# A change to a kernel

A Trainium2 kernel in Tile. Each change is traced through the code before it is run; then its result is given, and at the end why.

## The inputs

The reference program's inputs, by name, type and shape:

~~~text
x: float32 [6250, 128]
src: int32 [200000]
dst: int32 [200000]
edge_attr_128: float32 [200000, 128]
L0_gnn_W: float32 [128, 384]
L0_gnn_b: float32 [128]
L1_gnn_W1_l: float32 [128, 128]
L1_gnn_b1: float32 [128]
L1_gnn_W1_r: float32 [128, 128]
L1_gnn_W2_l: float32 [128, 128]
L1_gnn_b2: float32 [128]
L1_gnn_W2_r: float32 [128, 128]
~~~

## The kernel

This version passes the check below. Parts that the changes do not touch are left out, as marked.

~~~python
from contextlib import ExitStack
import concourse.bass as bass
import concourse.tile as tile
from concourse import mybir
from concourse._compat import with_exitstack
from concourse.expressions import smin
from concourse.masks import make_identity
F32 = mybir.dt.float32
F16 = mybir.dt.float16
BF16 = mybir.dt.bfloat16
F32R = mybir.dt.float32r
I32 = mybir.dt.int32
I16 = mybir.dt.int16
U8 = mybir.dt.uint8
# ... lines 15 to 18 left out
IN_ORDER = mybir.DependencyInfo(mybir.DependencyClass.NoSync, mybir.DependencyReason.DATA)
P = 128
D = 128
U = 8
EG = P * U
FBW = 448
CH = 4
PAD = 1 << 20
EPS = 1e-5
# ... lines 28 to 38 stand in the diff
RUN = 14
XB = 4
TAIL = 64
AHEAD = 2
FIRSTS = 4
HALF = 256
REGIONS = (
# ... lines 46 to 64 left out
def kernel_body(ctx: ExitStack, tc: tile.TileContext, x, srcl, dstl, edge, w0t, b0, w1l, b1, w1r, w2l, b2, w2r, out):
    nc = tc.nc
    N = x.shape[0]
    E = edge.shape[0]
    NB = -(-N // P)
    NP = NB * P
    NJ = -(-NB // NC3)
    G = srcl.shape[1] // U
    GU = G * U
    NR = len(REGIONS)
# ... lines 75 to 82 stand in the diff
        if i * RUN < GC:
            regions.append((i * RUN, min((i + 1) * RUN, GC) if i + 1 < NR else GC) + reg)
    stretches = []
    for g0, g1, *reg in regions:
        for g in range(g0, g1, reg[2]):
# ... lines 88 to 94 stand in the diff
    EARLY = NS - 6
# ... lines 96 to 110 stand in the diff
    begin_of = {place[k][0]: slot_of[k] for k in reversed(order)}
    unit_d = dram.tile([GU + 2], F32, name="unit_d")
    at_d = dram.tile([GU], F32, name="at_d")
    limits_d = dram.tile([3, NR], F32, name="limits_d")
    x1_d = dram.tile([NP, D], F32, name="x1_d")
    gen = ctx.enter_context(tc.tile_pool(name="gen", bufs=1))
    trip_i = gen.tile([1, 1], I32, name="trip_i")
    fast = ExitStack()
    const = fast.enter_context(tc.tile_pool(name="const", bufs=1))
    small = fast.enter_context(tc.tile_pool(name="small", bufs=4))
    work = fast.enter_context(tc.tile_pool(name="work", bufs=2))
    keep = fast.enter_context(tc.tile_pool(name="keep", bufs=1))
    ident = const.tile([P, P], F32, name="ident")
    w_sb = [const.tile([P, 2 * D], F32, name=f"w{i}_sb") for i in range(3)]
    we_sb = const.tile([P, D], F32, name="we_sb")
    b_sb = [const.tile([P, D], F32, name=f"b{i}_sb") for i in range(3)]
    eps = const.tile([P, 1], F32, name="eps")
# ... lines 128 to 134 stand in the diff
    c_early = keep.tile([P, P, NJ], I32, name="c_early")
    build = ExitStack()
    lists = build.enter_context(tc.tile_pool(name="lists", bufs=1))
    p_e = lists.tile([P, GC, U, 2], F16, name="p_e")
    q_e = lists.tile([P, GC, U, 2], F16, name="q_e")
    w_e = lists.tile([P, GC, U, 2], I16, name="w_e")
    rel = lists.tile([P, G, U], F16, name="rel")
    at_i = lists.tile([1, places], I32, name="at_i")
# ... lines 143 to 150 stand in the diff
    setup = ExitStack()
    once = setup.enter_context(tc.tile_pool(name="setup", bufs=1))
    spsum = setup.enter_context(tc.tile_pool(name="spsum", bufs=1, space=bass.MemoryType.PSUM))
    unit = once.tile([1, G, U], F32, name="unit")
    at = once.tile([1, G, U], F32, name="at")
    room = once.tile([1, G, U], F32, name="room")
    far = once.tile([P, GU], F32, name="far")
    starts, seam, most = (once.tile([1, NS], F32, name=name) for name in ("starts", "seam", "most"))
    q_n = once.tile([P, GU], F16, name="q_n")
    p_n = once.tile([P, GU], F16, name="p_n")
    w_n = once.tile([P, GU], F16, name="w_n")
    shift = once.tile([P, EG + U], F16, name="shift")
    dst_i = once.tile([P, GU], I32, name="dst_i")
    src_i = once.tile([P, GU], I32, name="src_i")
    b_i = once.tile([P, GU], I32, name="b_i")
    j_i = once.tile([P, GU], I32, name="j_i")
# ... lines 167 to 172 left out
    for g0, g1, n, w, k, sw, win in regions:
# ... lines 174 to 183 left out
    for key, t in [*pick.items(), *pick_l.items()]:
# ... lines 185 to 193 left out
        whole = -(-unused // (P * n)) if key[1] == 0 else 0
        empty = -(-unused // (P * n))
        if key[1] == 0:
            nc.gpsimd.affine_select(
                out=t3, in_=t3, compare_op=ALU.is_equal, fill=0.0, base=0, pattern=[[e, P // e], [0, e]], channel_multiplier=-1
            )
            nc.gpsimd.memset(t3[:, :empty, :], 0.0)
        else:
            nc.gpsimd.affine_select(
                out=t3, in_=t3, compare_op=ALU.is_equal, fill=0.0, base=pad_p, pattern=[[0, P // e], [0, e]], channel_multiplier=-1
            )
            if empty < P // e:
                nc.gpsimd.memset(t3[:, empty:, :], 0.0)
    nc.gpsimd.memset(shift, 0.0)
    nc.gpsimd.affine_select(
# ... lines 209 to 214 stand in the diff
    for i, (wl, wr) in enumerate(((w1l, w1r), (w2l, w2r))):
        nc.scalar.dma_start(w_sb[i + 1][:, :D], wl)
        nc.scalar.dma_start(w_sb[i + 1][:, D:], wr)
    for i, b in enumerate((b0, b1, b2)):
        nc.scalar.dma_start(b_sb[i], bass.AP(tensor=b.tensor, offset=b.offset, ap=[[0, P], [1, D]]))
    by_u = lambda t: t.rearrange("p (u g) -> p g u", u=U)
    by_g = lambda t: t.rearrange("p (g u) -> p g u", u=U)
# ... lines 222 to 225 left out
    nc.vector.tensor_scalar(j_i, b_i, 171.0, None, op0=ALU.mult)
    nc.vector.tensor_scalar(j_i, j_i, 9, None, op0=ALU.arith_shift_right)
    nc.vector.scalar_tensor_tensor(by_u(w_n), by_g(j_i), -float(NC3), by_g(b_i), op0=ALU.mult, op1=ALU.add)
    d3 = dst_f.rearrange("p (g u) -> p g u", u=U)
    picked = spsum.tile([P, 2, 512], F32, name="picked")
    def firsts(k, g0, g1, n):
        full = min(g1, G - 1) if unused else g1
        if full > g0:
            nc.tensor.matmul(picked[:, k, g0:full], pick[n], d3[:, g0:full, 0], start=True, stop=True)
        if full < g1:
            nc.tensor.matmul(picked[:, k, full:g1], pick_l[n, 0], d3[:, full:g1, 0], start=True, stop=False)
            nc.tensor.matmul(picked[:, k, full:g1], pick_l[n, 1], d3[:, full:g1, pad_u], start=False, stop=True)
    runs = []
    for g0, g1, n in [r[:3] for r in regions]:
        if runs and runs[-1][2] == n:
            runs[-1] = (runs[-1][0], g1, n)
        else:
            runs.append((g0, g1, n))
    for g0, g1, n in runs:
        firsts(0, g0, g1, n)
    firsts(1, 0, G, U)
    nc.gpsimd.memset(eps, EPS)
    nc.vector.tensor_copy(first, picked[:, :, :G])
    lined = spsum.tile([1, U, 256], F32, name="lined")
    for t in range(U):
        nc.tensor.matmul(lined[:, t, :G], ident[:, 16 * t : 16 * t + 1], first[:, 0, :], start=True, stop=True)
    for k in range(0, U, 2):
        nc.scalar.copy(unit[:, :, k : k + 2].rearrange("o g t -> o t g"), lined[:, k : k + 2, :G])
    def from_first(to, k):
        nc.vector.tensor_tensor(
            to.rearrange("p (g u) -> p g u", u=U),
            d3,
            first[:, k, :].unsqueeze(2).to_broadcast([P, G, U]),
            op=ALU.subtract,
        )
    from_first(far, 0)
    nc.vector.scalar_tensor_tensor(far, far, float(NJ), j_i, op0=ALU.mult, op1=ALU.add)
    nc.vector.tensor_scalar(by_u(q_n), far.rearrange("p (g u) -> p g u", u=U), NONE, None, op0=ALU.min)
    for z, lay in ((p_n, p_e), (q_n, q_e), (w_n, w_e)):
        for s0 in range(0, U, 2):
            pt = spsum.tile([P, 2, 256], F32, name="pt", bufs=2)
# ... lines 267 to 272 left out
            to = lay[:, :, s0 : s0 + 2, :].rearrange("p g s t -> p s g t")
# ... lines 274 to 279 left out
    nc.vector.tensor_scalar(rel.rearrange("p g u -> p (g u)"), far, NONE, None, op0=ALU.min)
    si = 0
    while si < NS:
        g0, k = stretches[si][:2]
# ... lines 284 to 286 left out
        units = unit[:, g0 : g0 + m * k].rearrange("o (m j) u -> o m (j u)", j=k)
        nc.vector.tensor_copy(starts[:, si : si + m], units[:, :, 0])
        if si == 0:
            nc.vector.memset(starts[:, 0:1], 0.0)
        nc.vector.tensor_tensor(
            at[:, g0 : g0 + m * k].rearrange("o (m j) u -> o m (j u)", j=k),
            units,
            starts[:, si : si + m].unsqueeze(2).to_broadcast([1, m, k * U]),
            op=ALU.subtract,
# ... lines 296 to 302 stand in the diff
            flat(room)[:, g0 * U : g1 * U : n],
            0.0,
            float(NJ),
            op0=ALU.max,
            op1=ALU.mult,
        )
    for g, ng, n, w, k, sw, win in stretches[-2:]:
        nc.vector.tensor_scalar(at[:, g : g + ng], at[:, g : g + ng], float(regions[-1][5] - sw), None, op0=ALU.add)
    nc.vector.tensor_copy(first_i, unit[:, :, 0])
    nc.vector.memset(seam[:, 0:1], 0.0)
    nc.vector.tensor_tensor(seam[:, 1:], starts[:, 1:], starts[:, : NS - 1], op=ALU.subtract)
# ... lines 314 to 320 stand in the diff
    nc.sync.dma_start(unit_d[1 : GU + 1].unsqueeze(0), flat(unit))
    for end, u in ((0, 0), (GU + 1, GU - 1)):
        nc.sync.dma_start(unit_d[end : end + 1].unsqueeze(0), flat(unit)[:, u : u + 1])
    nc.sync.dma_start(at_d.unsqueeze(0), flat(at))
    nc.vector.memset(bad, 0.0)
    nc.vector.memset(worse, 0.0)
    nc.vector.tensor_scalar(
        bad[:, 1:2], starts[:, NS - 1 : NS], -1.0, float(NC * P - TAIL), op0=ALU.mult, op1=ALU.add
# ... lines 329 to 334 stand in the diff
        return normed_to_rows(xt, deviations(moments(xt)))
    def moments(xt):
        st = small.tile([P, 6], F32, name="st")
        nc.vector.bn_stats(st, xt)
        mv = small.tile([P, 2], F32, name="mv")
        nc.vector.bn_aggr(mv, st)
        return mv
    def deviations(mv):
        rstd = small.tile([P, 2], F32, name="rstd")
        nc.scalar.activation(rstd[:, 0:1], mv[:, 1:2], AF.Sqrt, bias=eps, scale=1.0)
        return mv, rstd
    def normed_to_rows(xt, pair):
        mv, rstd = pair
        nc.vector.reciprocal(rstd[:, 0:1], rstd[:, 0:1])
        nc.vector.scalar_tensor_tensor(rstd[:, 1:2], mv[:, 0:1], -1.0, rstd[:, 0:1], op0=ALU.mult, op1=ALU.mult)
# ... lines 350 to 373 stand in the diff
        nc.sync.dma_start(xt[:n, :], x[b * P : b * P + n, :])
        return xt
    edges = build.enter_context(tc.tile_pool(name="edges", bufs=5))
    zeroed = build.enter_context(tc.tile_pool(name="zeroed", bufs=1))
    rings = build.enter_context(tc.tile_pool(name="rings", bufs=1))
    hots = build.enter_context(tc.tile_pool(name="hots", bufs=3))
    HP = U * WINMAX + P - WINMAX
    HP += HP % 2
    padded = [zeroed.tile([P, HP], F32, name=f"hot{i}") for i in range(3)]
    ring_of = {}
    for i in (1, 2, 3, 4):
        if i == 1:
            end_ring = rings.tile([P, ENDS[1] * NJ], I32, name="end_ring")
        else:
            ring_of[(NS - i) % 3] = rings.tile([P, SWMAX * NJ], I32, name=f"ring{i}")
    for t in [ring_of[0], *padded, ring_of[1], ring_of[2], end_ring]:
        nc.gpsimd.memset(t.bitcast(F32), 0.0)
    bpsum = build.enter_context(tc.tile_pool(name="bpsum", bufs=2, space=bass.MemoryType.PSUM))
# ... lines 392 to 395 left out
    def group_values(ap, engine, most):
        _, values = nc.values_load_multi_w_load_instructions(
# ... lines 398 to 400 left out
    def onehots(to, index, n, m):
        nc.vector.tensor_tensor(
            to.rearrange("p t (c two) -> p t c two", two=2),
            iota[:, :m].rearrange("p (c two) -> p c two", two=2).unsqueeze(1).to_broadcast([P, n, m // 2, 2]),
            index.unsqueeze(2).to_broadcast([P, n, m // 2, 2]),
            op=ALU.is_equal,
        )
    def weigh(hot, g, m):
        pairs = hot.rearrange("p t (c two) -> p t c two", two=2)
        nc.vector.tensor_tensor(
            pairs, pairs, w_e[:, g].bitcast(BF16).unsqueeze(2).to_broadcast([P, U, m // 2, 2]), op=ALU.mult
        )
    def carries():
# ... lines 414 to 421 stand in the diff
            nc.vector.tensor_tensor(
                carry[:, 1 + i * half : 1 + (i + 1) * half],
                flat_q[:, T1 - 1 + i * half : T1 - 1 + (i + 1) * half],
                pu[:, :half].unsqueeze(2).to_broadcast([P, half, 2]),
                op=ALU.subtract,
            )
            if i == 0:
                nc.vector.tensor_tensor(
                    carry[:, 0:1],
                    flat_q[:, T1 - 2 : T1 - 1],
# ... lines 432 to 437 stand in the diff
        e = edges.tile([P, U, D], F32, name="edge_t")
        at_e = min(g * EG, E - EG)
        nc.sync.dma_start(e, edge[at_e : at_e + EG, :].rearrange("(p u) f -> p u f", u=U))
        hot = padded[g % len(padded)]
        nc.vector.tensor_tensor(
            hot[:, : U * win].rearrange("p (u w) -> p u w", w=win),
            iota[:, :win].unsqueeze(1).to_broadcast([P, U, win]),
            rel[:, g, :].unsqueeze(2).to_broadcast([P, U, win]),
            op=ALU.is_equal,
        )
        ps = bpsum.tile([P, 512], F32, name="pe", bufs=2)
        for u in range(U):
            behind = yield
            mm = nc.tensor.matmul(ps[:, :P], e[:, u, :], hot[:, u * win : u * win + P], start=u == 0, stop=u == U - 1)
            if behind is not None:
                tc.add_manual_dep(mm.ins, behind.name, IN_ORDER, reason="in turn with the counts")
        if g % FIRSTS == 0:
            bases[:] = group_values(first_i[0:1, g : min(g + FIRSTS, G)], ET.DVE, N - 1)
        to = aggE[:, bass.ds(bases[g % FIRSTS], win)]
# ... lines 457 to 475 left out
    def load_chunk(i):
        if i * XB >= NB:
            return
        xc = edges.tile([P, XB, D], F32, name="x_c", bufs=2)
        b0, b1 = i * XB, min((i + 1) * XB, NB)
        whole = b1 if last == P or b1 < NB else b1 - 1
        if whole < b1:
            nc.gpsimd.memset(xc[:, whole - b0, :], 0.0)
            nc.sync.dma_start(xc[:last, whole - b0, :], x[whole * P :, :])
        if whole > b0:
            nc.sync.dma_start(xc[:, : whole - b0, :], x[b0 * P : whole * P, :].rearrange("(b p) f -> p b f", p=P))
        chunks[i] = xc
    def first_layer(b):
        if b % XB == 1:
# ... lines 490 to 496 stand in the diff
    before = None
    counted = None
    writes = []
    block = 0
    for i in range(2):
        load_chunk(i)
    for si, (g0, ng, n, w, k, sw, win) in enumerate(stretches):
        nq = NJ * w
        ring = ring_of[si % 3] if si < NS - 1 else end_ring
        wide_write = sw if si < NS - 1 else TAIL
        if before is not None and n > 1:
            v = value(seam_i[0:1, si : si + 1], ET.Pool, (SWMAX - 1) * NJ)
            nc.gpsimd.tensor_copy(ring[:, :NJ], before[:, bass.ds(v, NJ)])
# ... lines 510 to 515 stand in the diff
            sq = hots.tile([P, U, NQ + NQ % 2], BF16, name="sq")
            onehots(sq[:, :, :even], q_e[:, g], U, even)
            if nq < P and n > 1:
                weigh(sq[:, :, :even], g, even)
            else:
                weigh(sp, g, P)
            here = at_i[0:1, place_of(g) : place_of(g) + U // n]
            if n > 1:
                to_put = group_values(here, ET.Activation, (sw - w) * NJ)
                to_add = group_values(here, ET.Pool, (sw - w) * NJ)
            elif g == g0:
                of_stretch = at_i[0:1, place_of(g) : place_of(g) + ng * U]
                to_put = group_values(of_stretch, ET.Activation, (sw - w) * NJ)
# ... lines 529 to 537 left out
            for j in range(0, len(live), 2):
                units = live[j : j + 2]
                pu = bpsum.tile([P, 2 * HALF], F32, name="pu", bufs=6)
                for i, t0 in enumerate(units):
                    for t in range(t0, t0 + n):
                        mm = nc.tensor.matmul(
# ... lines 544 to 549 left out
                    if n == 1:
                        slot = t0 + 1 if t0 != live[0] else 1
                        for j0, (sp_b, t) in enumerate(last_tiles):
                            mm = nc.tensor.matmul(
# ... lines 554 to 565 left out
                for i, t0 in enumerate(units):
# ... lines 567 to 569 left out
                    to = ring[:, bass.ds(to_add[t0 // n], NJ)]
                    add = nc.gpsimd.tensor_tensor(to, to, fore[:, i, :], op=ALU.add)
# ... lines 572 to 581 left out
            if g % 3 == 1 and block < NB:
                writes.append(first_layer(block))
# ... lines 584 to 586 left out
        else:
            begin = value(first_i[0:1, g0 : g0 + 1], ET.Pool, N - 1) * NJ
        write = nc.gpsimd.dma_start(counts_d[:, bass.ds(begin, wide_write * NJ)], ring[:, : wide_write * NJ])
        if si >= EARLY:
            tc.declare_no_dep(write.ins, group="early", reason="it begins behind the first block, or all is computed again")
            tc.add_to_no_dep_group("behind", write.ins)
        if si == EARLY - 1:
            tc.add_to_no_dep_group("early", load_counts(nc.gpsimd, c_early, 0).ins)
        before = ring
    assert block == NB and summed == GU and not writes
# ... lines 597 to 609 stand in the diff
            return
# ... lines 611 to 628 stand in the diff
        kind, p0, p1, engine = PIECES[q]
# ... lines 630 to 635 stand in the diff
        else:
            two = c4[:, 2 * p0 : 2 * p1, :, 2].rearrange("p (j two) d -> p j d two", two=2)
        wide[i, q] = t
        return copy(t[:, : p1 - p0], two)
    def split(g, on_pool=False):
        k0, k1 = g * SPLIT, min((g + 1) * SPLIT, NB)
        high = terms[:, k0:k1, :D]
        above = nc.scalar.copy(high, feats[:, k0:k1, :])
        engine = nc.gpsimd if on_pool else nc.vector
        below = engine.tensor_tensor(
            terms[:, k0:k1, D : 2 * D], feats[:, k0:k1, :], high.bitcast(F32), op=ALU.subtract
        )
        return above, below
# ... lines 649 to 655 stand in the diff
        at_t, at_w = ((40, 44) if begins else (38, 44)) if to_last == 1 else ((24, 32) if begins else (20, 28))
        dense = hT = None
# ... lines 658 to 663 stand in the diff
                next(chain, None)
                widen(i + 1, 3)
                widen(i + 1, 4)
                next(chain, None)
                fetch_own(i + 2)
                fetch_x(i + 2)
            for q, (to, piece) in enumerate(((i + 1, 5), (i + 2, 0), (i + 2, 1), (i + 2, 2))):
                if s == begin_of[q + 1]:
                    if q == 0:
# ... lines 673 to 678 stand in the diff
                if s == at_t:
                    hT, mm = transposed(h, psum.tile([P, P], F32, name="pt"))
# ... lines 681 to 687 stand in the diff
                tc.add_manual_dep(mm.ins, dense.ins.name, IN_ORDER, reason="when its operand should be there")
# ... lines 689 to 697 stand in the diff
        chains[i] = after(i)
# ... lines 699 to 706 stand in the diff
        y = work.tile([P, D], F32, name="y", bufs=3)
        nc.vector.tensor_reduce(y, ps[:, : NK * D].rearrange("p (k f) -> p f k", k=NK), AX.X, ALU.add)
        if layer == 0:
# ... lines 710 to 738 stand in the diff
            tests.append(all_right())
        elif at > 2:
            next(tests[1], None)
        xt = xts.pop(i)
        nc.vector.scalar_tensor_tensor(xt, y, 0.0, xt, op0=ALU.max, op1=ALU.add)
# ... lines 744 to 755 stand in the diff
        nexts = aggE[:, 2 * GU : 3 * GU].bitcast(I32)
        later(nc.gpsimd.memset(nexts[P - 32 :, GU - U :], PAD))
        later(nc.gpsimd.dma_start(nexts[: P - 1, :], dstl[1:, :]))
        later(nc.gpsimd.dma_start(nexts[P - 1 :, : GU - U], dstl[0:1, U:]))
        if unused:
            first_of_last = bass.AP(
                tensor=dstl.tensor, offset=dstl.offset + pad_p * GU + (G - 1) * U, ap=[[0, 1], [1, 1]]
            )
            later(nc.gpsimd.dma_start(nexts[P - 1 :, GU - 2 * U : GU - 2 * U + 1], first_of_last))
        RU = RUN * U
        assert NR * RU == GU
        rows = late.tile([NR, 5, RU], F32, name="rows")
        for i in range(3):
            later(nc.gpsimd.dma_start(rows[:, i], unit_d[i : i + GU].rearrange("(r e) -> r e", e=RU)))
        later(nc.gpsimd.dma_start(rows[:, 3], at_d.rearrange("(r e) -> r e", e=RU)))
# ... lines 771 to 779 left out
        for i, (g0, g1, n, w, k, sw, win) in enumerate(regions):
# ... lines 781 to 793 left out
        if unused:
            tail = dst[:, GU - U :]
# ... lines 796 to 803 left out
        wide = small.tile([P, NR], F32, name="wide", bufs=1)
# ... lines 805 to 841 left out
    def all_right():
# ... lines 843 to 846 left out
        for k, op in ((0, ALU.max), (1, ALU.add)):
            pf = psum.tile([P, P], F32, name="pf", tag="pt")
            nc.tensor.transpose(pf[:1, :], highest[:, k : k + 1], ident)
            nc.vector.tensor_reduce(bad[:, 4 + k : 5 + k], pf[:1, :], AX.X, op)
        nc.vector.tensor_scalar(bad[:, 5:6], bad[:, 5:6], float(E), None, op0=ALU.not_equal)
        nc.vector.tensor_scalar(bad, bad, 0.5, None, op0=ALU.is_gt)
        again = small.tile([1, 1], F32, name="again")
        nc.vector.tensor_reduce(again, bad, AX.X, ALU.max)
        again_i = small.tile([1, 1], I32, name="again_i")
        nc.vector.tensor_copy(again_i, again)
        yield
        again_d = dram.tile([1, 1], I32, name="again_d")
        nc.sync.dma_start(again_d, again_i)
        nc.sync.dma_start(trip_i, again_d)
    def highest_count(c):
        tops = c.bitcast(U8).rearrange("p d (j b) -> p (d j) b", b=4)[:, :, 3]
# ... lines 863 to 878 stand in the diff
        fetch_x(i)
    turns = {}
    def in_turn(engine, to):
        if engine in turns:
            tc.add_manual_dep(to.ins, turns[engine], IN_ORDER, reason="in the order in which TensorE asks for them")
        turns[engine] = to.ins.name
    for kind, q in FIRST_STEPS:
        if kind == "split":
            above, below = split(q)
            in_turn("ACT", above)
# ... lines 889 to 896 stand in the diff
        neighbours(i)
# ... lines 898 to 903 stand in the diff
        general(tc, tables, x, srcl, dstl, edge, w0t, b0, w1l, b1, w1r, w2l, b2, w2r, out)
def general(tc, tables, x, srcl, dstl, edge, w0t, b0, w1l, b1, w1r, w2l, b2, w2r, out):
    nc = tc.nc
    N = x.shape[0]
    E = edge.shape[0]
    NB = -(-N // P)
    NP = NB * P
    G = srcl.shape[1] // U
    NFB = -(-NP // FBW)
    NW = max(NP, NFB * FBW)
    chunks = [(c, min(CH, NB - c)) for c in range(0, NB, CH)]
    last = N - (NB - 1) * P
    with ExitStack() as ctx:
        const = ctx.enter_context(tc.tile_pool(name="gconst", bufs=1))
        keep = ctx.enter_context(tc.tile_pool(name="gkeep", bufs=1))
        small = ctx.enter_context(tc.tile_pool(name="gsmall", bufs=3))
        work = ctx.enter_context(tc.tile_pool(name="gwork", bufs=2))
        psum = ctx.enter_context(tc.tile_pool(name="gpsum", bufs=2, space=bass.MemoryType.PSUM))
        edges = ctx.enter_context(tc.tile_pool(name="gedges", bufs=2))
        hots = ctx.enter_context(tc.tile_pool(name="ghots", bufs=2))
        x_sb = keep.tile([P, NB, D], F32, name="x_sb")
        hT = keep.tile([P, NP], F32, name="hT_all")
        aggS = keep.tile([P, NW], F32, name="aggS")
        aggE = keep.tile([P, NW], F32, name="aggE_all")
# ... lines 928 to 938 left out
        ident = const.tile([P, P], F32, name="gident")
# ... lines 940 to 944 left out
        iota = const.tile([P, FBW], F32, name="giota")
        nc.gpsimd.iota(iota, pattern=[[1, FBW]], base=1, channel_multiplier=0, allow_small_or_imprecise_dtypes=True)
# ... lines 947 to 957 left out
        def keep_rows(h, c, n, table):
            nc.scalar.dma_start(table[c * P : (c + n) * P, :].rearrange("(b p) f -> p b f", p=P), h[:, :n, :])
            pt = psum.tile([P, CH * P], F32, name="gpt", tag="pt")
# ... lines 961 to 994 left out
        def sums(table, first):
            with tc.For_i(0, G, 1) as g:
                idx = small.tile([P, U], I32, name="idx")
                nc.vector.tensor_copy(idx, src_sb[:, bass.ds(g * U, U)])
                at = small.tile([P, U], F32, name="gat")
                nc.vector.tensor_copy(at, rel[:, bass.ds(g * U, U)])
                m = edges.tile([P, U, D], F32, name="msg", tag="msg")
                for u in range(U):
                    nc.gpsimd.indirect_dma_start(
                        out=m[:, u, :],
                        out_offset=None,
                        in_=table[:, :],
                        in_offset=bass.IndirectOffsetOnAxis(ap=idx[:, u : u + 1], axis=0),
# ... lines 1008 to 1015 left out
                for k in range(NFB):
# ... lines 1017 to 1020 left out
                    for u in range(U):
                        hot = hots.tile([P, FBW], F32, name="hotk", tag="hot")
# ... lines 1023 to 1027 left out
                    for acc, ps in [(a, q) for (_, a, _), q in zip(msgs, pss)] + ([(deg, pd)] if first else []):
                        to = acc[:, k * FBW : (k + 1) * FBW]
# ... lines 1030 to 1033 left out
        for c, n in chunks:
            at = slice(c * P, (c + n) * P)
# ... lines 1036 to 1046 left out
        def sage(c, n, wl, wr, bias):
            at = slice(c * P, (c + n) * P)
# ... lines 1049 to 1059 left out
        for c, n in chunks:
            add_relu(c, n, sage(c, n, "w2l", "w2r", "b2"))
            full = n if c + n < NB or last == P else n - 1
# ... lines 1063 to 1068 left out
def kernel(x, src, dst, edge_attr_128, L0_gnn_W, L0_gnn_b, L1_gnn_W1_l, L1_gnn_b1, L1_gnn_W1_r, L1_gnn_W2_l, L1_gnn_b2, L1_gnn_W2_r):
# ... lines 1070 to 1076 left out
    at = starts[:, None] + np.arange(EG)
# ... lines 1078 to 1106 left out
~~~

## The check

Each version is built for the chip and then run in the instruction-level simulator with its race detector on. The run must end, and the outputs must be finite and agree with the reference within bounds. A version can fail by a data race, a semaphore race, a deadlock, NaN or inf, wrong values, a read of memory that it has not written, or a refusal by the build. The simulator fills memory that was never written with NaN and refuses most reads of bytes that still belong to an earlier tile. Tile gives a tile its slot at its first write; tiles of one tag take their slots in the order in which the code first writes them, while other ready work may be reordered; a deadlock over slots is found when the kernel is built.

## Change 1, to the kernel above

~~~diff
--- before.py
+++ after.py
@@ -28,11 +28,19 @@
 NK = 2
 NC3 = 3
 PIECES = (("pair", 0, 4, 1), ("pair", 4, 8, 0), ("pair", 8, 12, 1), ("pair", 12, 17, 1), ("third", 0, 4, 0), ("third", 4, 8, 1))
+GC = 184
+GT = 183
+LISTS = ((1466, 1484), (1483, 1501), (1499, 1518), (1517, 1535), (1533, 1550), (1549, 1563))
+BT = 3
+ROWS = 3
+TESTS = 12
+AT_ROWS, AT_SUMS, AT_CHAIN = 28, 24, 25
+FROM = 4
 FIRST_STEPS = (
     (0, 0), ("split", 0), ("split", 1), ("split", 2), (0, 1), (0, 2), (0, 3), ("split", 3), ("split", 4), (0, 4), (0, 5),
     ("split", 5), ("split", 6), (1, 0), (1, 1), (1, 2),
 )
-WIDE = 5
+WIDE = 4
 WIDES = (5, 6)
 SPLIT = 8
 NONE = 2047.0
@@ -75,8 +83,14 @@
     last = N - (NB - 1) * P
     unused = G * EG - E
     assert unused % U == 0
-    GC = G
-    NC = NB
+    NT = len(LISTS)
+    NC = NB - NT
+    NX = G - GT
+    live_in_last = U - unused // P
+    NE = sum(t1 - t0 for t0, t1 in LISTS)
+    NL = (NX - 1) * U + live_in_last
+    assert LISTS[-1][1] == GT * U + NL and LISTS[0][0] > GT * U
+    CU = GC * U
     win_of = lambda g: REGIONS[min(g // RUN, NR - 1)][4]
     regions = []
     for i, reg in enumerate(REGIONS):
@@ -88,7 +102,7 @@
             stretches.append((g, min(reg[2], g1 - g), *reg))
     size_of = [n for _, ng, n, *_ in stretches for _ in range(ng)]
     place_of = lambda g: sum(U // n for n in size_of[:g])
-    places = place_of(G)
+    places = place_of(GC)
     g, ng, *reg = stretches.pop()
     stretches += [(g, ng - 1, *reg[:3], ENDS[0], reg[4]), (g + ng - 1, 1, *reg[:3], ENDS[1], reg[4])]
     NS = len(stretches)
@@ -96,15 +110,19 @@
     dram = ctx.enter_context(tc.tile_pool(name="dram", bufs=1, space=bass.MemoryType.DRAM))
     counts_d = dram.tile([P, (NP + SWMAX) * NJ], I32, name="counts_d")
     r_d = [dram.tile([NP, D], F32, name=f"r{i}_d") for i in range(3)]
+    rows_d = [dram.tile([NP, D], F32, name=f"rows{i}_d") for i in range(3)]
     TW = NK * D + 2
     assert NB == NC3 * (NJ - 1) + 1 and NJ % 2 == 1
     place = {}
     for q, (kind, p0, p1, _) in enumerate(PIECES):
+        these = {}
         for p in range(p0, p1):
             for two in range(2):
                 k = NC3 * p + two if kind == "pair" else NC3 * (2 * p + two) + 2
                 if k < NB:
-                    place[k] = (q, p - p0, two)
+                    these[k] = (q, p - p0, two)
+        for k in sorted(these, key=lambda k: k < NC):
+            place[k] = these[k]
     order = list(place)
     assert sorted(order) == list(range(NB))
     slot_of = {k: s for s, k in enumerate(order)}
@@ -128,7 +146,10 @@
     rdeg = const.tile([P, NB], F32, name="rdeg")
     deg = const.tile([P, NB], F32, name="deg")
     worse = const.tile([P, 8], F32, name="worse")
-    bad = const.tile([1, 8], F32, name="bad")
+    bad = const.tile([1, 8 + 2 * NT + 1], F32, name="bad")
+    slot_e = const.tile([P, NE], F16, name="slot_e")
+    row_i = const.tile([P, NL], I32, name="row_i")
+    iota_p = const.tile([P, P], F16, name="iota_p")
     first = const.tile([P, 2, G], F32, name="first")
     feats = keep.tile([P, NB, D], F32, name="feats")
     aggE = keep.tile([P, NP + WINMAX], F32, name="aggE")
@@ -143,8 +164,9 @@
     first_i = lists.tile([1, G], I32, name="first_i")
     G1 = next(g for g, _, n, *_ in stretches if n == 1)
     T1 = G1 * U
-    carry = lists.tile([P, GU - T1 + 1, 2], F16, name="carry")
-    steps = lists.tile([1, GU - T1], F32, name="steps")
+    carry = lists.tile([P, CU - T1 + 1, 2], F16, name="carry")
+    steps = lists.tile([1, CU - T1], F32, name="steps")
+    listed = lists.tile([U * NX, 2, P], F32, name="listed")
     seam_i = lists.tile([1, NS], I32, name="seam_i")
     NQ = max(w for _, _, _, w, *_ in regions) * NJ
     iota = lists.tile([P, NQ + NQ % 2], F16, name="iota")
@@ -209,6 +231,7 @@
         out=shift, in_=shift, compare_op=ALU.not_equal, fill=1.0, base=-(U - 1), pattern=[[1, EG + U]], channel_multiplier=-U
     )
     nc.gpsimd.iota(iota, pattern=[[1, NQ + NQ % 2]], base=0, channel_multiplier=0, allow_small_or_imprecise_dtypes=True)
+    nc.gpsimd.iota(iota_p, pattern=[[1, P]], base=0, channel_multiplier=0, allow_small_or_imprecise_dtypes=True)
     nc.scalar.dma_start(w_sb[0][:, :D], w0t[D : 2 * D, :])
     nc.scalar.dma_start(w_sb[0][:, D:], w0t[:D, :])
     nc.scalar.dma_start(we_sb, w0t[2 * D :, :])
@@ -242,7 +265,7 @@
         else:
             runs.append((g0, g1, n))
     for g0, g1, n in runs:
-        firsts(0, g0, g1, n)
+        firsts(0, g0, g1 if g1 < GC else G, n)
     firsts(1, 0, G, U)
     nc.gpsimd.memset(eps, EPS)
     nc.vector.tensor_copy(first, picked[:, :, :G])
@@ -296,7 +319,8 @@
         )
         si += m
     flat = lambda t: t.rearrange("o g u -> o (g u)")
-    nc.vector.tensor_tensor(room, at, room, op=ALU.min)
+    nc.vector.memset(at[:, GC:], 0.0)
+    nc.vector.tensor_tensor(room[:, :GC], at[:, :GC], room[:, :GC], op=ALU.min)
     for g0, g1, n in runs:
         nc.vector.tensor_scalar(
             at_i[:, place_of(g0) : place_of(g1 - 1) + U // n],
@@ -314,7 +338,7 @@
     nc.vector.tensor_tensor(seam[:, 1:], seam[:, 1:], most[:, : NS - 1], op=ALU.min)
     nc.vector.tensor_scalar(seam, seam, 0.0, float(NJ), op0=ALU.max, op1=ALU.mult)
     nc.vector.tensor_copy(seam_i, seam)
-    nc.vector.tensor_tensor(steps, flat(unit)[:, T1:], flat(unit)[:, T1 - 1 : GU - 1], op=ALU.subtract)
+    nc.vector.tensor_tensor(steps, flat(unit)[:, T1:CU], flat(unit)[:, T1 - 1 : CU - 1], op=ALU.subtract)
     nc.vector.tensor_scalar(
         steps, steps, float(max(r[3] for r in regions)), float(NJ), op0=ALU.min, op1=ALU.mult
     )
@@ -329,6 +353,16 @@
     )
     nc.vector.tensor_scalar(
         bad[:, 3:4], starts[:, EARLY : EARLY + 1], -1.0, float((max(order[:AHEAD]) + 1) * P), op0=ALU.mult, op1=ALU.add
+    )
+    for j, (t0, t1) in enumerate(LISTS):
+        b = NC + j
+        nc.vector.tensor_scalar(bad[:, 8 + j : 9 + j], flat(unit)[:, t0 : t0 + 1], float(1 - b * P), None, op0=ALU.add)
+        if j + 1 < NT:
+            nc.vector.tensor_scalar(
+                bad[:, 8 + NT + j : 9 + NT + j], flat(unit)[:, t1 : t1 + 1], -1.0, float((b + 1) * P), op0=ALU.mult, op1=ALU.add
+            )
+    nc.vector.tensor_scalar(
+        bad[:, 7 + 2 * NT : 8 + 2 * NT], unit[:, GC, 0:1], -1.0, float(NC * P), op0=ALU.mult, op1=ALU.add
     )
     setup.close()
     def normed(xt):
@@ -350,24 +384,27 @@
         h = work.tile([P, D], F32, name="h")
         nc.scalar.activation(h, xt, AF.Relu, bias=rstd[:, 1:2], scale=rstd[:, 0:1])
         return h
-    def products(layer, b, h, pt, pz, queue):
+    def products(layer, b, h, pt, pz):
         hT, _ = transposed(h, pt)
-        _, write = times_weights(layer, b, hT, pz, queue)
+        _, write = times_weights(layer, b, hT, pz)
         return write
     def transposed(h, pt):
         mm = nc.tensor.transpose(pt, h, ident)
         hT = work.tile([P, P], F32, name="hT")
         nc.scalar.copy(hT, pt)
         return hT, mm
-    def times_weights(layer, b, hT, pz, queue):
+    def times_weights(layer, b, hT, pz):
         at = slice(b * P, (b + 1) * P)
         mm = nc.tensor.matmul(pz, hT, w_sb[layer], start=True, stop=True)
         nc.scalar.copy(feats[:, slot_of[b], :], pz[:, :D])
         r = work.tile([P, D], F32, name="r", bufs=3)
         nc.vector.tensor_tensor(r, pz[:, D:], b_sb[layer], op=ALU.add)
-        return mm, lambda: queue.dma_start(r_d[layer][at, :], r)
+        def write():
+            nc.scalar.dma_start(rows_d[layer][at, :], feats[:, slot_of[b], :])
+            nc.sync.dma_start(r_d[layer][at, :], r)
+        return mm, write
     def load_x(b):
-        xt = work.tile([P, D], F32, name="xt", bufs=4)
+        xt = work.tile([P, D], F32, name="xt", bufs=5)
         n = P if b + 1 < NB else last
         if n < P:
             nc.gpsimd.memset(xt, 0.0)
@@ -414,8 +451,8 @@
         ones = small.tile([1, P], F32, name="ones", bufs=1)
         nc.vector.memset(ones, 1.0)
         flat_q = q_e.rearrange("p g u two -> p (g u) two")
-        half = (GU - T1) // 2
-        assert half <= 512 and 2 * half == GU - T1
+        half = (CU - T1) // 2
+        assert half <= 512 and 2 * half == CU - T1
         for i in range(2):
             pu = bpsum.tile([P, 2 * HALF], F32, name="pu", bufs=6)
             nc.tensor.matmul(pu[:, :half], ones, steps[:, i * half : (i + 1) * half], start=True, stop=True)
@@ -432,6 +469,27 @@
                     pu[:, 0:1].unsqueeze(2).to_broadcast([P, 1, 2]),
                     op=ALU.subtract,
                 )
+    def list_load(s):
+        for k, a in enumerate((srcl, dstl)):
+            at_s = bass.AP(tensor=a.tensor, offset=a.offset + P // U * s * GU + GT * U, ap=[[U, NX], [GU, P // U], [1, U]])
+            nc.sync.dma_start(listed.bitcast(I32)[s * NX : (s + 1) * NX, k].rearrange("g (a u) -> g a u", u=U), at_s)
+    def list_rows():
+        nc.vector.tensor_copy(listed, listed.bitcast(I32))
+        pu = bpsum.tile([P, 2 * HALF], F32, name="pu", bufs=6)
+        for k in range(2):
+            nc.tensor.transpose(pu[:, k * HALF : k * HALF + U * NX], listed[:, k], ident[: U * NX, : U * NX])
+        by_s = lambda k: pu[:, k * HALF : k * HALF + U * NX].rearrange("p (s g) -> p g s", g=NX)
+        slot = small.tile([P, NL], F32, name="slot", bufs=1)
+        full = (NX - 1) * U
+        for to, k in ((row_i, 0), (slot, 1)):
+            nc.vector.tensor_copy(to[:, :full].rearrange("p (g s) -> p g s", s=U), by_s(k)[:, : NX - 1, :])
+            nc.vector.tensor_copy(to[:, full:], by_s(k)[:, NX - 1, U - live_in_last :])
+        e = 0
+        for j, (t0, t1) in enumerate(LISTS):
+            nc.vector.tensor_scalar(
+                slot_e[:, e : e + t1 - t0], slot[:, t0 - GT * U : t1 - GT * U], -float((NC + j) * P), NONE, op0=ALU.add, op1=ALU.min
+            )
+            e += t1 - t0
     bases = []
     def edge_sums(g):
         win = win_of(g)
@@ -490,7 +548,7 @@
             load_chunk(b // XB + 1)
         h = normed(chunks[b // XB][:, b % XB, :])
         pu = bpsum.tile([P, 2 * HALF], F32, name="pu", bufs=6)
-        return products(0, b, h, pu[:, :P], pu[:, P : P + 2 * D], nc.sync)
+        return products(0, b, h, pu[:, :P], pu[:, P : P + 2 * D])
     share = lambda n: {4: 1.0, 2: 1.1, 1: 1.1}[n]
     shares = sum(share(n) * ng for _, ng, n, *_ in stretches)
     spent = 0.0
@@ -510,6 +568,10 @@
         for g in range(g0, g0 + ng):
             if g == RUN:
                 carries()
+            if RUN < g <= RUN + U:
+                list_load(g - RUN - 1)
+            if g == 2 * RUN:
+                list_rows()
             sp = hots.tile([P, U, P], BF16, name="sp")
             onehots(sp, p_e[:, g], U, P)
             even = nq + nq % 2
@@ -597,13 +659,18 @@
     build.close()
     late = fast.enter_context(tc.tile_pool(name="late", bufs=1, reuse_waits="tile"))
     terms = late.tile([P, NB, TW], F32R, name="terms")
-    loads = fast.enter_context(tc.tile_pool(name="loads", bufs=3, reuse_waits="tile"))
+    loads = fast.enter_context(tc.tile_pool(name="loads", bufs=2, reuse_waits="tile"))
     wides = [
         fast.enter_context(tc.tile_pool(name=f"wides{i}", bufs=n, reuse_waits="tile")) for i, n in enumerate(WIDES)
     ]
+    tail = fast.enter_context(tc.tile_pool(name="tail", bufs=2, reuse_waits="tile"))
+    tws = [tail.tile([P, BT, TW], F32R, name=f"tw{i}", bufs=1) for i in range(2)]
     psum = fast.enter_context(tc.tile_pool(name="psum", bufs=2, space=bass.MemoryType.PSUM))
     nc.vector.memset(terms[:, :, NK * D :].bitcast(F32), 1.0)
-    blocks = [(layer, b) for layer in range(3) for b in order]
+    for tw in tws:
+        nc.vector.memset(tw[:, :, NK * D :].bitcast(F32), 1.0)
+    dense_order = [b for b in order if b < NC]
+    blocks = [(layer, b) for layer in range(3) for b in dense_order]
     loaded, wide, own, sums, chains, waiting = {}, {}, {}, {}, {}, []
     def fetch(i):
         if i >= len(blocks):
@@ -611,18 +678,20 @@
         if i == 0:
             loaded[i] = c_early
             return
-        c = loads.tile([P, P, NJ], I32, name="c")
+        c = loads.tile([P, P, NJ], I32, name="c") if i % 3 else c_early
         load = load_counts(nc.sync, c, blocks[i][1])
         if i < AHEAD:
             tc.declare_no_dep(load.ins, group="behind", reason="they begin behind these blocks, or all is computed again")
         loaded[i] = c
     def fetch_own(i):
-        if i >= len(blocks):
+        if isinstance(i, int) and i >= len(blocks):
             return
-        layer, b = blocks[i]
-        r = work.tile([P, D], F32, name="own", bufs=3)
+        layer, b = block_of(i)
+        r = work.tile([P, D], F32, name="own", bufs=4)
         nc.sync.dma_start(r, r_d[layer][b * P : (b + 1) * P, :])
         own[i] = r
+    def block_of(i):
+        return blocks[i] if isinstance(i, int) else i
     def widen(i, q):
         if i >= len(blocks):
             return
@@ -630,6 +699,10 @@
         turn = (i * len(PIECES) + q) % sum(WIDES)
         t = wides[turn < WIDES[1]].tile([P, WIDE, P, 2], F32R, name="wide")
         copy = nc.vector.tensor_copy if engine else nc.scalar.copy
+        if p1 - p0 > WIDE:
+            alone[i] = tail.tile([P, P], F32R, name="alone")
+            copy(alone[i], loaded[i].bitcast(U8).rearrange("p d (j b) -> p j d b", b=4)[:, p1 - 1, :, 0])
+            p1 -= 1
         c4 = loaded[i].bitcast(U8).rearrange("p d (j b) -> p j d b", b=4)
         if kind == "pair":
             two = c4[:, p0:p1, :, :2]
@@ -649,7 +722,7 @@
     NG = -(-NB // SPLIT)
     def neighbours(i):
         layer, b = blocks[i]
-        begins, ends = b == order[0], b == order[-1]
+        begins, ends = b == dense_order[0], b == dense_order[-1]
         ps = psum.tile([P, 512], F32, name="ps", bufs=3)
         m = NK * D + 2 * (layer == 0)
         to_last = waiting_for(i - 1)
@@ -658,6 +731,10 @@
         chain = chains.pop(i - 1, iter(()))
         turn = ends and layer < 2
         for s, k in enumerate(order):
+            for event in events.pop((i, s), ()):
+                mm = event()
+                if mm is not None and dense is not None:
+                    tc.add_manual_dep(mm.ins, dense.ins.name, IN_ORDER, reason="in its turn among the dense products")
             if turn and s and s % SPLIT == 0 and s // SPLIT < NG - 1:
                 split(s // SPLIT - 1, on_pool=s // SPLIT % 2 == 0)
             if s == 0:
@@ -673,6 +750,8 @@
                         next(chain, None)
                     widen(to, piece)
                     if q == 0:
+                        if i + 1 == 2 * NC:
+                            highest_count(loaded[i + 1])
                         fetch(i + 4)
             if waiting and s in (at_t, at_w):
                 to, b_w, h = waiting[0]
@@ -681,7 +760,7 @@
                 else:
                     waiting.pop()
                     pz = psum.tile([P, 2 * D], F32, name="pz")
-                    mm, write = times_weights(to, b_w, hT, pz, nc.gpsimd)
+                    mm, write = times_weights(to, b_w, hT, pz)
                     write()
                     if begins:
                         split(NG - 1)
@@ -689,9 +768,8 @@
             if layer == 0 and s == 1:
                 nc.tensor.matmul(ps[:, :D], aggE[:, b * P : (b + 1) * P], we_sb, start=False, stop=False)
             q, p, two = place[k]
-            dense = nc.tensor.matmul(
-                ps[:, :m], wide[i, q][:, p, :, two], terms[:, s, :m], start=s == 0, stop=s == NB - 1
-            )
+            counts = wide[i, q][:, p, :, two] if p < WIDE else alone[i]
+            dense = nc.tensor.matmul(ps[:, :m], counts, terms[:, s, :m], start=s == 0, stop=s == NB - 1)
         if turn:
             split(NG - 2, on_pool=True)
         sums[i] = ps
@@ -699,8 +777,8 @@
     def waiting_for(i):
         return 1 + blocks[i][0] if i >= 0 else 0
     def after(i):
-        layer, b = blocks[i]
-        at = i % NB
+        layer, b = block_of(i)
+        at = i % NC if isinstance(i, int) else -1
         ps, r = sums.pop(i), own.pop(i)
         if layer == 0:
             nc.vector.tensor_copy(deg[:, b : b + 1], ps[:, NK * D : NK * D + 1])
@@ -710,29 +788,27 @@
             xt = xts.pop(i)
             nc.vector.tensor_tensor(y, y, r, op=ALU.add)
             nc.vector.scalar_tensor_tensor(xt, y, 0.0, xt, op0=ALU.max, op1=ALU.add)
-            kept[0] = nc.gpsimd.dma_start(x1_d[b * P : (b + 1) * P, :], xt)
+            nc.sync.dma_start(x1_d[b * P : (b + 1) * P, :], xt)
             mv = moments(xt)
             yield
             pair = deviations(mv)
             yield
-            next_layer(1, b, normed_to_rows(xt, pair))
-            if at == NB - 1:
+            next_layer(1, b, normed_to_rows(xt, pair), at < 0)
+            if at == NC - 1:
                 nc.vector.tensor_scalar(rdeg, deg, 1.0, None, op0=ALU.max)
                 nc.vector.reciprocal(rdeg, rdeg)
             yield
         add = nc.vector.scalar_tensor_tensor(y, y, rdeg[:, b : b + 1], r, op0=ALU.mult, op1=ALU.add)
         if layer == 1:
-            if at == 0:
+            if at == TESTS:
                 tests.append(windows_right())
             with tc.issue_after(add.ins):
-                if at == 0:
-                    highest_count(c_early)
-                elif at > 1:
+                if at > TESTS + 1:
                     next(tests[0], None)
             yield
             h = work.tile([P, D], F32, name="h")
             nc.scalar.activation(h, y, AF.Relu)
-            next_layer(2, b, h)
+            next_layer(2, b, h, at < 0)
             yield
             yield
         if at == 0:
@@ -744,12 +820,98 @@
         n = P if b + 1 < NB else last
         nc.scalar.dma_start(out[b * P : b * P + n, :], xt[:n, :])
         yield
-    def next_layer(layer, b, h):
-        waiting.append((layer, b, h))
-    kept = [None]
+    def next_layer(layer, b, h, listed):
+        (tail_waiting if listed else waiting).append((layer, b, h))
     def later(it):
-        tc.add_manual_dep(it.ins, kept[0].ins.name, IN_ORDER, reason="the first layer goes before the tests")
         return it
+    events, alone, tail_waiting, gathered, ready, tail_sums, tail_chain = {}, {}, [], {}, {}, {}, []
+    batches = []
+    e = 0
+    for j, (t0, t1) in enumerate(LISTS):
+        for t in range(t0, t1, BT):
+            n = min(BT, t1 - t)
+            batches.append((j, t - GT * U, e, n, t == t0, t + n == t1))
+            e += n
+    assert FROM + len(batches) < NC - 1
+    def gather(layer, m):
+        if m >= len(batches):
+            return
+        _, t, _, n, _, _ = batches[m]
+        rows = tail.tile([P, BT, D], F32, name="rows_t", bufs=ROWS)
+        for u in range(n):
+            nc.gpsimd.indirect_dma_start(
+                out=rows[:, u, :],
+                out_offset=None,
+                in_=rows_d[layer][:, :],
+                in_offset=bass.IndirectOffsetOnAxis(ap=row_i[:, t + u : t + u + 1], axis=0),
+            )
+        gathered[m] = rows
+    def prepare(layer, m):
+        _, _, e, n, _, _ = batches[m]
+        rows, tw = gathered.pop(m), tws[m % 2]
+        hot = tail.tile([P, BT, P], F32R, name="hot_t")
+        nc.scalar.copy(tw[:, :n, :D], rows[:, :n, :])
+        nc.vector.tensor_tensor(
+            hot[:, :n, :],
+            iota_p.unsqueeze(1).to_broadcast([P, n, P]),
+            slot_e[:, e : e + n].unsqueeze(2).to_broadcast([P, n, P]),
+            op=ALU.is_equal,
+        )
+        nc.vector.tensor_tensor(tw[:, :n, D : 2 * D], rows[:, :n, :], tw[:, :n, :D].bitcast(F32), op=ALU.subtract)
+        ready[m] = hot, tw
+        gather(layer, m + ROWS)
+    def sum_rows(layer, m):
+        j, _, _, n, begins, ends = batches[m]
+        width = NK * D + 2 * (layer == 0)
+        hot, tw = ready.pop(m)
+        if begins:
+            tail_sums[0] = psum.tile([P, 512], F32, name="ps_t", bufs=1)
+        ps = tail_sums[0]
+        first_mm = None
+        for u in range(n):
+            mm = nc.tensor.matmul(ps[:, :width], hot[:, u, :], tw[:, u, :width], start=begins and u == 0, stop=ends and u == n - 1)
+            first_mm = first_mm or mm
+            if layer == 0 and begins and u == 0:
+                b = NC + j
+                nc.tensor.matmul(ps[:, :D], aggE[:, b * P : (b + 1) * P], we_sb, start=False, stop=False)
+        if ends:
+            sums[layer, NC + j] = ps
+            tail_chain.append(after((layer, NC + j)))
+        return first_mm
+    def go_on(ends):
+        next(tail_chain[0], None)
+        if ends:
+            tail_chain.pop()
+    def turn_rows():
+        to, b, h = tail_waiting[0]
+        hT, mm = transposed(h, psum.tile([P, P], F32, name="pt"))
+        tail_waiting[0] = to, b, hT
+        return mm
+    def rows_times_weights():
+        to, b, hT = tail_waiting.pop()
+        mm, write = times_weights(to, b, hT, psum.tile([P, 2 * D], F32, name="pz"))
+        write()
+        return mm
+    def at_step(i, s, event):
+        events.setdefault((i + s // NB, s % NB), []).append(event)
+    for layer in range(3):
+        d0 = layer * NC
+        for m in range(ROWS):
+            at_step(d0 + 1, 0, lambda layer=layer, m=m: gather(layer, m))
+        for m, (j, _, _, _, begins, ends) in enumerate(batches):
+            i = d0 + FROM + m
+            at_step(i - 1, AT_ROWS, lambda layer=layer, m=m: prepare(layer, m))
+            at_step(i, AT_SUMS, lambda layer=layer, m=m: sum_rows(layer, m))
+            if begins:
+                at_step(i, 2, lambda key=(layer, NC + j): fetch_own(key))
+                at_step(i, 2, lambda key=(layer, NC + j): fetch_x(key))
+            if ends:
+                for k in range(3):
+                    at_step(i, AT_CHAIN + 5 * k, lambda k=k: go_on(k == 2))
+                if layer < 2:
+                    at_t, at_w = ((20, 28), (38, 44))[layer == 0]
+                    at_step(i, AT_CHAIN + at_t, turn_rows)
+                    at_step(i, AT_CHAIN + at_w, rows_times_weights)
     def windows_right():
         dst, far = aggE[:, :GU], aggE[:, GU : 2 * GU]
         later(nc.gpsimd.dma_start(dst.bitcast(I32), dstl))
@@ -863,16 +1025,16 @@
         nc.vector.tensor_reduce(worse[:, 7:8], tops, AX.X, ALU.max)
     xts = {}
     def fetch_x(i):
-        if i >= len(blocks):
+        if isinstance(i, int) and i >= len(blocks):
             return
-        layer, b = blocks[i]
+        layer, b = block_of(i)
         if layer == 0:
             xts[i] = load_x(b)
         elif layer == 2:
-            xts[i] = work.tile([P, D], F32, name="xt", bufs=4)
+            xts[i] = work.tile([P, D], F32, name="xt", bufs=5)
             nc.sync.dma_start(xts[i], x1_d[b * P : (b + 1) * P, :])
     tests = []
-    for i in range(4):
+    for i in range(3):
         fetch(i)
     for i in range(2):
         fetch_own(i)
@@ -889,8 +1051,9 @@
             in_turn("DVE", below)
         else:
             in_turn("DVE" if PIECES[q][3] else "ACT", widen(kind, q))
+    fetch(3)
     for i, (layer, _) in enumerate(blocks):
-        if layer == 2 and i % NB == NB - 8:
+        if layer == 2 and i % NC == NC - 8:
             trip = nc.values_load(
                 trip_i[0:1, 0:1], min_val=0, max_val=1, skip_runtime_bounds_check_because="it is 0 or 1"
             )
@@ -898,6 +1061,7 @@
         loaded.pop(i)
     for _ in chains.pop(len(blocks) - 1):
         pass
+    assert not events and not tail_waiting and not tail_chain
     fast.close()
     tables = [dram.tile([NP, D], F32, name=f"table{i}") for i in range(3)]
     with tc.If(trip > 0):
~~~

### Trace

1. The hunks, in order.
- Constants: `GC = 184`, `GT = 183`, six `LISTS`, `BT = 3`, `ROWS = 3`, and `WIDE` 5→4.
- Sizes: `NC = NB - NT`, `NX`, `NL`, `NE`, `CU`. `places` is cut at `GC`.
- DRAM `rows_d`, and `place` sorted within each piece.
- SBUF: `slot_e`, `row_i`, `iota_p`, `listed`, a wider `bad`, shorter `carry` and `steps`.
- Setup: `firsts` runs on to `G`, `at[:, GC:]` is zeroed, `bad` gets new columns.
- `times_weights` also writes `rows_d`. `xt` gets 5 slots and `own` 4.
- `list_load` and `list_rows` build the list tables.
- `loads` drops to 2 with `c_early` as the third. Pool `tail` and `tws` are added.
- `alone` holds the fifth pair, and `events` run inside `neighbours`.
- `after` takes tuple keys, the tests move, and `gather`, `prepare`, `sum_rows` and the schedule are added.

2. Sizes. The pieces give 17 pair positions, so NJ=17 and NB=49, and then NC=43. `LISTS[-1][1] == GT * U + NL` gives NL=1563-1464=99=12·8+3, so NX=13, G=196 and `live_in_last`=3. `NR * RU == GU` holds: 14·112=1568. NE=18+18+19+18+17+14=104. The asserts agree.

3. Is every slot of the shortened setup written? `p_e`, `q_e` and `w_e` end at GC, and their filling lines are left out. `carry` needs CU-T1+1 entries, and both copies are bounded by `half=(CU-T1)//2`. `at[:, GC:]` is memset before `at_d` is stored, and `room[:, :GC]` alone is read. `firsts(0, g0, g1 if g1 < GC else G, n)` still fills groups 184 to 195 of `picked`. `bad` has 21 columns. The new writes hit 8..13, 14..18 and 19, and column 20 keeps the memset zero. The legs that this step can see are written.

4. The list tables. `list_load(s)` runs at g=15..22, s=0..7, and fills partitions 13s..13s+12, 104 in all, both planes. `list_rows` at g=28 comes later. `tensor_copy(listed, listed.bitcast(I32))` overlaps exactly, element on element, so neither port overwrites an unread element. Each transpose gives [128,104] at columns 0 and 256 of a 512-column bank, and neither accumulates, so clearing the bits is harmless. Tile t=8g+s reads column 13s+g. The last group takes s=5..7 as positions 96..98, which matches three live units. `slot_e` covers all 104 columns, and PAD values are capped at 2047, so they never equal 0..127.

5. Could a padded source index leave `rows_d`? The host lines are left out. `general` gathers straight from `src_sb` through `idx`, over the same padded layout, so nothing printed gives an invalid source.

6. Piece 3 has five pairs. `widen` copies pair 16, lane 0, to `alone[i]`, lowers p1 to 16, then fills four places. The reader takes `alone[i]` when p=4, and only k=48 exists there. Block i+1's copy is made in block i, so two are live in two slots. The 17 pair positions are covered once each.

7. The count buffers. Block 0 has `c_early`, blocks 1 and 2 have `loads`. `fetch(3)` rewrites `c_early` only after all six `(0, q)` steps. In block i, `widen(i+1, 5)` precedes `fetch(i+4)`, and (i+4)%3=(i+1)%3. `highest_count(loaded[86])` precedes `fetch(89)`, and block 86 is again the first dense block. Middle trip i=85 and last fetch i+4=128 both follow that pattern. No early overwrite.

8. The schedule. Batches are 6+6+7+6+6+5=36, so layer 0 spans blocks 4..39. Batch m is prepared at (3+m, 28) and summed at (4+m, 24). `tws[m % 2]` is rewritten at (5+m, 28), after that sum. `hot_t` has two slots and at most two live tiles. `gather(m+3)` comes after the readers of batch m. Partial batches read only `[:n]`. The ones columns of both `tws` are memset.

9. Is `rows_d[layer + 1]` complete before its gathers? Block 42's chain runs in block 43, with times at s=44, and the gather is at (44, 0). For layer 2 the last write is at (86, 32), the gather at (87, 0). The gather names `rows_d[layer][:, :]`, so every write is an earlier tracked access. The Trainium skill (DMA: Bandwidth & Descriptors) requires the completion wait between them, and a tracked dependency supplies that.

10. Is `feats` ready for the splits? The last listed block of layer 0 sums at (39, 24), turns at (40, 14) and multiplies at (40, 20). Layer 1 finishes 43 blocks later, at s=4 of its block 40. The turning block is 42. The sort puts 44, 47 ahead of 26..41, so the last slot, 48, is block 41, which `split(NG - 1)` takes at s=44, before s=48 reads it.

11. Slots and deadlock. A tail `xt` lives from s=2 of the opening block to step 35 of the ending one, up to seven blocks. Dense ones live are i-1, i, i+1, i+2, so 4+1=5 slots. `own` is consumed by the first `next(chain, None)`, giving 3+1=4. Slots come from a free pool, so the long-lived one does not block the others. `ps_t` has one slot: its reduce is in step 25, the next group's first matmul in the next block. `tail_waiting` is emptied before the next append. A tail `h` and a dense `h` make two.

12. PSUM late: `ps` 3, `pz` 2, `pt` 2, `ps_t` 1, eight banks exactly, as far as printed tags go. SBUF late: wides save 11·1024=11264 and loads 8704. `tail` costs 6192+1024+4608+3072=14896 before padding, plus about 1900 for const and work. It shrinks. The build phase grows a little through `listed`, `row_i`, `xt` and `own`, against savings in the three lists, and its total cannot be formed.

13. Chains and tests. `after` for layers 0 and 1 yields three times, matching three `go_on`. In layer 2 the middle is left out. The largest event is at block 125, below 129. `deg` for listed blocks is written by (39, 25), before `rdeg` in block 43. `windows_right` gets 29 calls of `next` instead of 47. Its yields are left out. A trip would only recompute through `general`.

14. Coverage. Group 183 starts about 23 nodes before 5504, and `TAIL=64` reaches beyond it, so blocks 0..42 read written counts. Groups 184 on belong to listed blocks only.

15. Weighing. No certain fault appears. The riskiest new access is the indirect gather of `rows_d`, closed by the order (43, 44) before (44, 0) and Tile's tracking. Remaining doubt lies in unseen uses of `G` against `GC`, the build-phase space and the test generator's length. The forecast is a pass.

Verdict before the run: it passes the check (chance of passing: 77 in 100).

### Result

The version passed the check.

## Why change 1 passed

A near version read memory that it had not written, or went out of bounds:

~~~text
RuntimeError: Attempt to read data for psum tensor picked_227 (id: 1) accessed memory that's partially uninitialized
~~~

From that version to this one:

~~~diff
--- before.py
+++ after.py
@@ -266,5 +266,5 @@
             runs.append((g0, g1, n))
     for g0, g1, n in runs:
-        firsts(0, g0, g1, n)
+        firsts(0, g0, g1 if g1 < GC else G, n)
     firsts(1, 0, G, U)
     nc.gpsimd.memset(eps, EPS)
~~~

The place most easily broken was `picked`. With `GC` now 184, the last region ends at `GC`, so the last entry of `runs` ends at 184. Yet `nc.vector.tensor_copy(first, picked[:, :, :G])` still reads all 196 columns of both planes, and `from_first(far, 0)` and the `lined` matmuls use plane 0 over all of `G`.

`firsts(1, 0, G, U)` writes plane 1 only. For plane 0 the line that keeps it right is `firsts(0, g0, g1 if g1 < GC else G, n)`. The last run then goes on to 196: `full` is 195, so one matmul fills columns up to 194, and the `pick_l` pair fills column 195.

The near version passed plain `g1`, which left columns 184 to 195 of plane 0, twelve of them, unwritten. Its message names a read of psum tensor `picked_227` that is "partially uninitialized". It does not name the reading instruction; the `tensor_copy` into `first` is the likely one, as the only printed reader of `picked`.

The rule, that PSUM must be written before it is read, comes from the check and this message. The gathers from `rows_d` hold by program order and the waits that Tile derives from it: the last layer-0 write is at (43, 44) and the gathers for the next layer start at (44, 0).

On a chip. No chip run of this version is shown, and a pass in the simulator leaves that open.

The trace in hindsight. The forecast was right. Step 3 decided it: "`firsts(0, g0, g1 if g1 < GC else G, n)` still fills groups 184 to 195 of `picked`". It did not name the `tensor_copy` that reads them, and step 15 ranked the gather of `rows_d` as riskier. One sentence of step 13 is false: "In layer 2 the middle is left out." The second version of `after` is printed whole, between the diff and the listing, and its layer 2 path has a single `yield`; the three `go_on` calls are safe there because `next(tail_chain[0], None)` tolerates a finished generator. Recounted and right: 104 list columns, 36 batches, blocks 4 to 39, events up to 125, 14896 bytes of `tail` before padding, 29 calls against 47. Step 14's "about 23 nodes" rests on no printed number. Steps 3, 5 and 13 rested partly on left-out lines. The pass settles, for the simulator, the build-phase space and the doubts over `G` against `GC`. That `windows_right` finishes in 29 calls is not shown directly.

To carry over. When a change shortens the range that a loop of matmuls fills, compare the union of the written PSUM columns, plane by plane, with the full slice that the later copy reads.
